# A change to a kernel

A Trainium2 kernel in raw Bass. Each change is traced through the code before it is run; then its result is given, and at the end why.

## The inputs

The reference program's inputs, by name, type and shape:

~~~text
x: float32 [2, 1024, 256]
ctx_1024: float32 [2, 77, 256]
mask_Bx1xS2_bk0: bool [2, 1, 77]
mask_BxSxS2_ik0: int32 [2, 1024, 77]
g_xattn: float32 [2]
g_ffn: float32 [2]
L0_xattn_W_out: float32 [256, 256]
L0_xattn_scale: float32 []
L0_xattn_log_C: float32 []
L0_ffn_router_w: float32 [8, 256]
L0_ffn_w1: float32 [256, 3072]
L0_ffn_w2: float32 [3072, 256]
L1_xattn_W_kv: float32 [256, 512]
L1_xattn_b_kv: float32 [512]
L1_xattn_W_q: float32 [256, 256]
L1_xattn_b_q: float32 [256]
L1_xattn_W_o: float32 [256, 256]
L1_xattn_b_o: float32 [256]
L1_ffn_U1: float32 [256, 64]
L1_ffn_V1: float32 [64, 1024]
L1_ffn_b1: float32 [1024]
L1_ffn_U2: float32 [1024, 64]
L1_ffn_V2: float32 [64, 256]
L1_ffn_b2: float32 [256]
~~~

## The kernel

This version passes the check below. Parts that the changes do not touch are left out, as marked.

~~~python
# ... lines 1 to 4 stand in the diff
F32R = mybir.dt.float32r
BF16 = mybir.dt.bfloat16
I32 = mybir.dt.int32
U8 = mybir.dt.uint8
ALU = mybir.AluOpType
ACT = mybir.ActivationFunctionType
AX = mybir.AxisListType
P = 128
B, S, E = 2, 1024, 256
H, DH = 16, 16
KEYS = 77
G = 2
HG = H // G
PAIRS = HG // 2
KM = P // 2
KL = KEYS - KM
RL = KL * HG
NC = PAIRS + 1
ROWS = KEYS * HG
T = 512
NT = T // P
NB = S // T
BL = B * NB
KE = E // P
WIDTHS = [256] * 4 + [512] * 4
NX = len(WIDTHS)
# ... lines 31 to 35 left out
RANK = 64
# ... lines 37 to 39 left out
EPS = 1e-5
CG = G * NC
SC, DEN, TURN, OUT, PRJ = (0, 1), (2, 3), 4, (5, 6), (7, 3)
# ... lines 43 to 55 stand in the diff
    return (1, 2, 0)[n % 3] if part == LAST else (1, 2, 0, 3)[n % 4]
def output_banks(part, n):
    return (5, 6) if n % 2 == 0 else (7, 3) if part == LAST or (part == FIRST and n < 5) else (4, 7)
# ... lines 59 to 62 left out
def flamingo(nc, x, ctx_rows, ctx_t, mask0, mask1, gates, logc, scale0, w_out_t, router_t, w1, w2, wk, wv, bk, bv,
             wq, bq, wo, bo, u1, v1, b1, u2, v2, b2, consts, out):
    stack = ExitStack()
    with stack:
        def sb(name, shape, dt=F32):
            return stack.enter_context(nc.sbuf_tensor(name, shape, dt))
        def sem(name):
# ... lines 70 to 76 stand in the diff
        minus_half, eps_sb = sb("minus_half", [P, NT]), sb("eps_sb", [P, NT])
        unit_raw = sb("unit_raw", [P, 2, KE + UC, UW])
        unit_h, unit_l = sb("unit_h", [P, 2, KE + UC, UW], F32R), sb("unit_l", [P, 2, KE + UC, UW], F32R)
        rt_raw, rth, rtl = sb("rt_raw", [P, KE, NX]), sb("rth", [P, KE, NX], F32R), sb("rtl", [P, KE, NX], F32R)
        w_out_sb, wo_sb = sb("w_out_sb", [P, KE, E]), sb("wo_sb", [P, KE, E])
        wqh, wql = sb("wqh", [P, KE, E], F32R), sb("wql", [P, KE, E], F32R)
        u1_sb, u2_sb, v2_sb = sb("u1_sb", [P, KE, RANK]), sb("u2_sb", [P, NF, RANK]), sb("v2_sb", [P, E])
        v1h, v1l = sb("v1h", [P, NF * P], F32R), sb("v1l", [P, NF * P], F32R)
        bk_sb, bq_sb, b1_sb = sb("bk_sb", [P, G]), sb("bq_sb", [P, G]), sb("b1_sb", [P, NF])
        bv_rows, bo_rows, b2_rows = sb("bv_rows", [P, E]), sb("bo_rows", [P, E]), sb("b2_rows", [P, E])
        gate_raw, gate = sb("gate_raw", [P, 4]), sb("gate", [P, 4])
        cap, scale_raw, scale_q = sb("cap", [P, 3]), sb("scale_raw", [P, 1]), sb("scale_q", [P, 1])
        cT = sb("cT", [P, B, KE, KEYS])
        kh, kl = sb("kh", [P, 2 * B, G, KEYS], F32R), sb("kl", [P, 2 * B, G, KEYS], F32R)
        k1 = sb("k1", [P, B, G, KEYS])
        ctx_wide_flat = sb("ctx_wide", [P, T])
        ctx_wide = ctx_wide_flat[:, 0:KE * (P + RL)].rearrange("p (k n) -> p k n", k=KE)
        mask0_sb = sb("mask0_sb", [P, B, 2], U8)
        ebias = sb("ebias", [P, B, 2])
        mbias = sb("mbias", [P, BL * NT, KEYS], BF16)
        mbT = sb("mbT", [KEYS, B * S], BF16)
        kdh, kdl = sb("kdh", [P, B, G, ROWS], F32R), sb("kdl", [P, B, G, ROWS], F32R)
        vd = sb("vd", [P, 2 * B, 2, E])
        xs = sb("xs", [P, BL * NT, E])
# ... lines 101 to 105 left out
        pr, gl = work[:], work[:, 0:4, :]
        ur, hf = work[:, 0:4, :], work[:, 4:8, :]
        wide = unit_raw[:].rearrange("p s k n -> p (s k n)")
        mask1_sb = wide[:, 0:BL * NT * KEYS].bitcast(I32).rearrange("p (t n) -> p t n", n=KEYS)
        wq_raw = wide[:, 3 * T:4 * T].rearrange("p (k n) -> p k n", k=KE)
        wide = xs[:, 2 * NT:, :].rearrange("p t n -> p (t n)")
        minus_raw, key_raw = wide[0:32, 0:G * ROWS], wide[0:KEYS, G * ROWS:(G + 1) * ROWS]
        v1_raw = work[:, 8:10, :].rearrange("p a n -> p (a n)")
# ... lines 114 to 120 stand in the diff
        hh, hl = (split[:, n].rearrange("p a g n -> p (a g) n") for n in range(2))
        ph, pl = split[:, 0, :, 0], split[:, 1, :, 0]
        mx, mxl, mxs = sb("mx", [P, NT, H]), sb("mxl", [P, NT, H]), sb("mxs", [P, NT, 2, H])
        mxT = sb("mxT", [32, 2, T], F32R)
        AT = BL * NT
        route_sb = sb("route_sb", [P, 6, AT, NX])
        rone = sb("rone", [P, 8, AT])
        comb, comb_now = sb("comb", [P, UNITS, AT]), sb("comb_now", [P, 2, AT])
        bank = stack.enter_context(nc.psum_tensor("bank", [P, 8, 512], F32))
        def tile_of(banks, t):
            return bank[:, banks[t // 2], (t % 2) * E:(t % 2 + 1) * E]
        gates_loaded, gates_ready = sem("gates_loaded"), sem("gates_ready")
        consts_loaded, context_loaded, weights_loaded = sem("consts_loaded"), sem("context_loaded"), sem("weights_loaded")
        vd_loaded, mask1_loaded = sem("vd_loaded"), sem("mask1_loaded")
        x_loaded = [sem(f"x_loaded{i}") for i in range(BL)]
        cleared, ready, pool_ready = sem("cleared"), sem("ready"), sem("pool_ready")
        keys_split, keys_act = sem("keys_split"), sem("keys_act")
        kd_ready, vd_ready = [sem(f"kd_ready{l}") for l in range(2 * B)], sem("vd_ready")
        carried, carried_pool, chain = sem("carried"), sem("carried_pool"), sem("chain")
        kv_done, kv_copied = sem("kv_done"), sem("kv_copied")
        unit_loaded = [sem("unit_loaded0"), sem("unit_loaded1")]
        unit_high, unit_low = sem("unit_high"), sem("unit_low")
        stat, aggr, vare, rstd_done, xn_done = sem("stat"), sem("aggr"), sem("vare"), sem("rstd_done"), sem("xn_done")
        turned, turned_high, turned_low = sem("turned"), sem("turned_high"), sem("turned_low")
        scored = [sem("scored0"), sem("scored1")]
# ... lines 146 to 151 stand in the diff
        added = [sem("added0"), sem("added1")]
        routed, logits, logits_turned = sem("routed"), sem("logits"), sem("logits_turned")
        odds, comb_ready = sem("odds"), sem("comb_ready")
        hidden, rectified, squared = sem("hidden"), sem("rectified"), sem("squared")
        high, low, down, mixed = sem("high"), sem("low"), sem("down"), sem("mixed")
        q_done, q_high, q_low = sem("q_done"), sem("q_high"), sem("q_low")
        rowscores, rowmax, rowrest, restmax = sem("rowscores"), sem("rowmax"), sem("rowrest"), sem("restmax")
        split_max, max_turned, max_ready = sem("split_max"), sem("max_turned"), sem("max_ready")
        biased = sem("biased")
        low1, low1_high, low1_low = sem("low1"), sem("low1_high"), sem("low1_low")
        inner, gelu_done, low2, low2_copied = sem("inner"), sem("gelu_done"), sem("low2"), sem("low2_copied")
        ffn_done, res_done = sem("ffn_done"), sem("res_done")
        stored = sem("stored")
# ... lines 165 to 197 left out
        def spread_keys(engine, b, l):
            for g in range(G):
                for dst, src in ((kdh, kh), (kdl, kl)):
# ... lines 201 to 206 left out
                    ins = engine.tensor_tensor(dst[:, b, g, PAIRS * P:ROWS].rearrange("p (k h) -> p k h", h=HG),
# ... lines 208 to 211 left out
        def _(sp):
# ... lines 213 to 217 left out
            sp.dma_start(cst[:], consts[:, 0:C_MINUS]).then_inc(consts_loaded, 16)
            for b in range(B):
                sp.dma_start(cT[:, b], ctx_t[b].rearrange("(k p) n -> p k n", p=P)).then_inc(context_loaded, 16)
            sp.dma_start(gate_raw[:], gates.partition_broadcast(P)).then_inc(gates_loaded, 16)
            sp.dma_start(cap[:, 0:1], logc.partition_broadcast(P)).then_inc(gates_loaded, 16)
            sp.dma_start(scale_raw[:], scale0.partition_broadcast(P)).then_inc(gates_loaded, 16)
            sp.wait_ge(cleared, 2)
            for b in range(B):
                for part, (k0, n, heads) in enumerate(((0, KM, 2), (KM, KL, HG))):
                    src = mask0[b, k0:k0 + n].unsqueeze(1).unsqueeze(1).to_broadcast([n, heads, 1])
                    sp.dma_start(mask0_sb[0:n * heads, b, part:part + 1], src).then_inc(context_loaded, 16)
                    src = ctx_rows[b, k0:k0 + n, :].unsqueeze(1).to_broadcast([n, heads, E])
                    sp.dma_start(vd[0:n * heads, b, part, :], src).then_inc(vd_loaded, 16)
            load_x(1)
            for dst, src in ((wk_sb, wk), (wv_sb, wv)):
                sp.dma_start(dst, src.rearrange("(k p) n -> p k n", p=P)).then_inc(weights_loaded, 16)
            sp.dma_start(bk_sb[:], bk).then_inc(weights_loaded, 16)
            sp.dma_start(bv_rows[:], bv.partition_broadcast(P)).then_inc(weights_loaded, 16)
            sp.dma_start(w_out_sb[:], w_out_t.rearrange("(k p) n -> p k n", p=P)).then_inc(weights_loaded, 16)
            sp.dma_start(mask1_sb, mask1.rearrange("b (t p) n -> p (b t) n", p=P)).then_inc(mask1_loaded, 16)
            sp.dma_start(minus_raw, consts[0:32, C_MINUS:C_KEY]).then_inc(mask1_loaded, 16)
            sp.dma_start(rt_raw[:], router_t.rearrange("(k p) n -> p k n", p=P)).then_inc(mask1_loaded, 16)
            sp.dma_start(wq_raw, wq.rearrange("(k p) n -> p k n", p=P)).then_inc(mask1_loaded, 16)
            for half in range(2):
                rs = slice(half * RANK, (half + 1) * RANK)
                sp.dma_start(v1_raw[rs], v1).then_inc(mask1_loaded, 16)
                sp.dma_start(v2_sb[rs, :], v2).then_inc(mask1_loaded, 16)
            for dst, src in ((bq_sb, bq), (b1_sb, b1)):
                sp.dma_start(dst[:], src).then_inc(mask1_loaded, 16)
            for dst, src in ((bo_rows, bo), (b2_rows, b2)):
                sp.dma_start(dst[:], src.partition_broadcast(P)).then_inc(mask1_loaded, 16)
            sp.dma_start(key_raw, consts[0:KEYS, C_KEY:C_END]).then_inc(mask1_loaded, 16)
            for dst, src in ((wo_sb, wo), (u1_sb, u1), (u2_sb, u2)):
                sp.dma_start(dst[:], src.rearrange("(k p) n -> p k n", p=P)).then_inc(mask1_loaded, 16)
            sp.wait_ge(ready, 3)
# ... lines 253 to 272 left out
        def _(pe):
# ... lines 274 to 277 left out
            def turn(s, i, k):
                if (s, i) not in order:
                    return
                pe.wait_ge(xn_done, NT * (norm_at[s, i] + 1))
                n = KE * order[s, i] + k
                if n:
                    pe.wait_ge(turned_low, n)
                if k == 0 and s == 2 and i:
                    pe.wait_ge(*((q_low, G) if i == 1 else (max_ready, i)))
                if k == 0 and s == 3:
                    pe.wait_ge(*((restmax, G * (i + 3) + 1) if i + 3 < BL else (max_ready, BL)))
                for t in range(NT):
                    ins = pe.transpose(bank[:, TURN, t * P:(t + 1) * P],
                                       xn[:, slot[s, i], t, k * P:(k + 1) * P], ident)
                ins.then_inc(turned, 1)
# ... lines 293 to 295 left out
            def scores(a, i, g, c):
                b, r = i // NB, rows_of(c)
                n = CG * i + NC * g + c
                s = bank[0:r, SC[n % 2], :]
                if n >= 2:
                    pe.wait_ge(capped if a == 0 else prob[1], n - 1)
                if a == 1 and i and n % CG == 0:
                    pe.wait_ge(max_ready, i + 1)
                if a == 1 and g == 1 and c < 2 and i + 1 < BL:
                    pe.wait_ge(rowmax, G * NT * (i + 2))
                ks = slice(P * c, P * c + r)
                if a == 0:
                    ins = split3(s, kdh[:, b, g, ks], kdl[:, b, g, ks], xTh[:, i, g, :], xTl[:, i, g, :], True, True)
                else:
                    pe.matmul(s, rows_of_key[:, ks], mbT[:, i * T:(i + 1) * T], start=True, stop=False,
                              skip_group_check=True)
                    split3(s, kdh[:, b, g, ks], kdl[:, b, g, ks], qh[:, i % 2, g, :], ql[:, i % 2, g, :], False, False)
                    ins = pe.matmul(s, minus_head[:, g, ks], mxT[:, i % 2, :], start=False, stop=True,
                                    skip_group_check=True)
                ins.then_inc(scored[a], 1)
            def weigh(a, i, g):
# ... lines 317 to 319 left out
                if i:
                    pe.wait_ge(normed[a], G * (i - 1) + g + 1)
                if i and g:
# ... lines 323 to 342 stand in the diff
                w = w_out_sb if a == 0 else wo_sb
                pe.wait_ge(normed[a], G * (i + 1))
                if i:
                    pe.wait_ge(added[a], NT * i)
                if a == 1:
                    pe.wait_ge(restmax, G * min(i + 3, BL))
                for t in range(NT):
                    for g in range(G):
                        ins = pe.matmul(tile_of(PRJ, t), at[:, g, t * P:(t + 1) * P], w[:, g, :],
                                        start=(g == 0), stop=(g == G - 1))
                    if t % 2:
                        ins.then_inc(projected[a], 1)
            def prepare_keys():
                pe.wait_ge(weights_loaded, 16 * 5)
                for b in range(B):
                    for g in range(G):
                        for k in range(KE):
                            ins = pe.matmul(bank[:, DEN[b], g * 128:g * 128 + KEYS], wk_sb[:, k, g * P:(g + 1) * P],
                                            cT[:, b, k, :], start=(k == 0), stop=(k == KE - 1))
                    ins.then_inc(kv_done, 1)
            def prepare_values(b):
                pe.wait_ge(keys_split, b + 1)
                for part, r in enumerate((P, RL)):
                    for k in range(KE):
                        ins = pe.matmul(bank[0:r, OUT[b], part * E:(part + 1) * E],
# ... lines 368 to 370 left out
            def prepare_mask(b):
                pe.wait_ge(ready, 4)
                pe.wait_ge(kv_copied, 2)
                for t in range(NB * NT):
                    ins = pe.transpose(bank[:, PRJ[b], :].bitcast(BF16)[0:KEYS, t * P:(t + 1) * P],
                                       mbias[:, b * NB * NT + t, :], ident_b[:])
                ins.then_inc(kv_done, 1)
            def attend0():
                for i in range(BL):
# ... lines 380 to 385 left out
                    if i == BL - 1:
                        pe.wait_ge(ready, 9)
                        route(0)
                    scores(0, i, 0, 2)
                    weigh(0, i - 1, 1)
                    if i == 0:
# ... lines 392 to 397 stand in the diff
                    scores(0, i, 1, 0)
                    if i == 0:
                        prepare_values(1)
                    scores(0, i, 1, 1)
                    turn(1, i - 2, 0)
                    scores(0, i, 1, 2)
                    turn(1, i - 2, 1)
                    if i == 0:
                        pe.wait_ge(kv_copied, 4)
                    weigh(0, i, 0)
                    if i == 0:
# ... lines 409 to 414 stand in the diff
                        pe.wait_ge(kv_copied, 6)
            def attend1():
                for i in range(BL):
                    last = i + 1 == BL
                    scores(1, i, 0, 0)
                    scores(1, i, 0, 1)
                    if not last:
                        queries(i + 1, 0)
                    scores(1, i, 0, 2)
                    weigh(1, i - 1, 1)
# ... lines 425 to 430 stand in the diff
                    scores(1, i, 1, 0)
                    turn(3, i - 2, 0)
                    scores(1, i, 1, 1)
                    scores(1, i, 1, 2)
                    turn(3, i - 2, 1)
# ... lines 436 to 443 stand in the diff
            def queries(i, g):
                xT_ready(2, i)
                if g or i:
                    pe.wait_ge(q_low, G * i + g)
                for k in range(KE):
                    gs = slice(g * P, (g + 1) * P)
                    ins = split3(bank[:, TURN, :], wqh[:, k, gs], wql[:, k, gs], xTh[:, i, k, :], xTl[:, i, k, :],
                                 k == 0, k == KE - 1)
                ins.then_inc(q_done, 1)
            def row_scores(i):
# ... lines 454 to 459 left out
                for g in range(G):
# ... lines 461 to 474 left out
                    for t in range(NT):
# ... lines 476 to 478 left out
                        ins = pe.matmul(o, qh[:, i % 2, g, t * P:(t + 1) * P], kdh[:, b, g, PAIRS * P:ROWS],
                                        start=False, stop=True)
                    ins.then_inc(rowrest, 1)
            def turn_max(i):
# ... lines 483 to 485 left out
                for t in range(NT):
                    ins = pe.transpose(bank[0:32, TURN, t * P:(t + 1) * P],
                                       mxs[:, t, :, :].rearrange("p a h -> p (a h)"), ident)
                ins.then_inc(max_turned, 1)
            def first_product(part, n):
                pair, c = divmod(n, UC)
                s, i = ORDER[part][pair % len(ORDER[part])]
                for k in range(KE):
                    ws = slice(c * P, (c + 1) * P)
                    ins = split3(bank[:, hidden_bank(part, n), :], unit_h[:, s, k, ws], unit_l[:, s, k, ws],
                                 xTh[:, i, k, :], xTl[:, i, k, :], k == 0, k == KE - 1)
                ins.then_inc(hidden, 1)
            def route(i):
                xT_ready(1, i if i in (0, BL - 1) else BL - 2)
                if i:
                    pe.wait_ge(odds, i)
                for k in range(KE):
                    ins = split3(bank[0:NX, TURN, :], rth[:, k, :], rtl[:, k, :], xTh[:, i, k, :], xTl[:, i, k, :],
                                 k == 0, k == KE - 1)
                ins.then_inc(routed, 1)
                pe.wait_ge(logits, i + 1)
                for t in range(NT):
                    ins = pe.transpose(bank[:, TURN, t * NX:(t + 1) * NX], lg[0:NX, t * P:(t + 1) * P],
                                       ident[0:NX, 0:NX])
                ins.then_inc(logits_turned, 1)
            def expert_step(v, part, step):
# ... lines 512 to 528 left out
                for t in range(NT):
                    ts = slice(t * P, (t + 1) * P)
                    ins = split3(tile_of(output_banks(part, pair), t), hh[:, n, ts], hl[:, n, ts],
# ... lines 532 to 534 left out
            def low_rank_in(i):
# ... lines 536 to 540 left out
                for k in range(KE):
                    xf = (xTh[:, i, k, :], xTl[:, i, k, :])
                    for m, part in enumerate(xf):
                        ins = pe.matmul(bank[k * RANK:(k + 1) * RANK, DEN[0], :], u1_sb[:, k, :], part.bitcast(F32),
                                        start=(m == 0), stop=(m == 1), skip_group_check=True)
                ins.then_inc(low1, 1)
            def low_rank_out(i):
# ... lines 548 to 554 left out
                for t in range(NT):
                    ins = pe.matmul(tile_of(PRJ, t), qq[:, i % 2, t * P:(t + 1) * P], v2_sb[:], start=True, stop=True)
                    if t % 2:
                        ins.then_inc(ffn_done, 1)
            def low_rank(i):
                for n in range(NF + 2):
# ... lines 561 to 570 left out
                    if n >= 3 and n % 2:
                        pe.wait_ge(gelu_done, NF * i + n - 1)
                        for j in (n - 3, n - 2):
                            rs = slice(RANK * (j % 2), RANK * (j % 2) + RANK)
                            ins = pe.matmul(bank[rs, OUT[i % 2], :], u2_sb[:, j, :], gl[:, j % 4, :],
                                            start=(j < 2), stop=(j >= NF - 2), skip_group_check=True)
                        ins.then_inc(low2, 1)
                    if n == 3:
                        low_rank_out(i - 1)
                    if n == 5:
                        low_rank_in(i + 1)
            pe.wait_ge(consts_loaded, 16)
# ... lines 583 to 600 stand in the diff
                expert_step(0, FIRST, step)
                if step == 3:
                    turn(1, BL - 1, 0)
                elif step == 4:
                    turn(1, BL - 1, 1)
# ... lines 606 to 625 left out
            pe.wait_ge(kd_ready[B], 1)
            pe.wait_ge(kd_ready[B + 1], 1)
            row_scores(0)
            turn_max(0)
            pe.wait_ge(max_ready, 1)
            attend1()
# ... lines 632 to 637 stand in the diff
                low_rank(i)
                if i == 0:
                    turn(3, BL - 1, 0)
                    turn(3, BL - 1, 1)
            low_rank_out(BL - 1)
        @block.scalar
        def _(act):
            def turned_high_copy(s, i, k):
                if (s, i) not in order:
                    return
                n = KE * order[s, i] + k
                act.wait_ge(turned, n + 1)
                nc.scalar.activation(xTh[:, i, k, :], bank[:, TURN, :], ACT.Copy).then_inc(turned_high, 1)
# ... lines 651 to 658 left out
            def exponent(a, i, n):
# ... lines 660 to 665 left out
                if i:
                    act.wait_ge(weighed[a], G * (i - 1) + g + 1)
                if a == 0:
                    act.wait_ge(capped, CG * i + n + 1)
                    part = c // PAIRS
                    nc.scalar.activation(pr[0:r, n, :], th[0:r, n % 2, :], ACT.Exp, scale=cap[0:r, 1:2],
                                         bias=ebias[0:r, i // NB, part:part + 1]).then_inc(prob[0], 1)
                else:
# ... lines 674 to 679 stand in the diff
                                     bias=bq_sb[:, g:g + 1]).then_inc(q_high, 1)
            def copy_max(i):
                act.wait_ge(max_turned, i + 1)
                nc.scalar.activation(mxT[:, i % 2, :], bank[0:32, TURN, :], ACT.Copy).then_inc(max_ready, 1)
            def route_odds(i):
                act.wait_ge(routed, i + 1)
                nc.scalar.activation(lg[0:NX, :], bank[0:NX, TURN, :], ACT.Copy).then_inc(logits, 1)
                act.wait_ge(logits_turned, i + 1)
                nc.scalar.activation(route_sb[:, 0, i * NT:(i + 1) * NT, :].rearrange("p t e -> p (t e)"),
                                     bank[:, TURN, 0:NT * NX], ACT.Exp, scale=-1.0).then_inc(odds, 1)
            def rectify(part, n, at_step):
                act.wait_ge(hidden, at_step)
                nc.scalar.activation(ur[:, n % 4, :], bank[:, hidden_bank(part, n), :], ACT.Relu).then_inc(rectified, 1)
            def hidden_high(part, n, at_step):
                act.wait_ge(squared, at_step)
                if part != FIRST or n >= 4:
                    act.wait_ge(down, at_step - (2 if part == LAST and STEPS <= n < SPAN else 4))
                nc.scalar.activation(hh[:, hidden_slot(part, n), :], hf[:, n % 4, :], ACT.Copy).then_inc(high, 1)
# ... lines 698 to 702 left out
            def low_rank_high(i):
# ... lines 704 to 706 left out
                nc.scalar.activation(ph[:, i % 2, :], bank[:, DEN[0], :], ACT.Copy).then_inc(low1_high, 1)
# ... lines 708 to 712 left out
            nc.scalar.mul(scale_q[:], scale_raw[:], DH ** -0.5).then_inc(gates_ready, 1)
# ... lines 714 to 717 left out
            for i in range(BL):
                for n in range(CG):
                    cap_scores(i, n)
# ... lines 721 to 726 stand in the diff
                        route_odds(0)
# ... lines 728 to 741 stand in the diff
                    turned_high_copy(1, BL - 1, 0)
                elif step == 4:
                    turned_high_copy(1, BL - 1, 1)
# ... lines 745 to 759 left out
            turned_high_copy(2, 1, 0)
            turned_high_copy(2, 1, 1)
            copy_max(0)
            for i in range(BL):
# ... lines 764 to 769 stand in the diff
                        queries_high(i + 1, n - 1)
                    if n == 7 and not last:
                        copy_max(i + 1)
                    if n >= 8:
# ... lines 774 to 781 stand in the diff
                    act.wait_ge(inner, m + 1)
                    if m >= 4:
# ... lines 784 to 854 left out
        def _(dve):
            v = nc.vector
            chained = [0]
            def link(ins):
                chained[0] += 1
                ins.then_inc(chain, 1)
                dve.wait_ge(chain, chained[0])
            def norm(s, i):
# ... lines 863 to 883 left out
                last = [m for m in norms[:n] if slot[m] == slot[s, i]]
                if last:
                    dve.wait_ge(turned, KE * (order[last[-1]] + 1))
                for t in range(NT):
                    v.tensor_scalar(xn[:, slot[s, i], t, :], xs[:, i * NT + t, :], mv[:, t, 0:1], rstd[:, t:t + 1],
                                    ALU.subtract, ALU.mult).then_inc(xn_done, 1)
            def turned_low_part(s, i, k):
                if (s, i) not in order:
                    return
# ... lines 893 to 907 stand in the diff
                if a == 1:
                    dve.wait_ge(biased, bias_at[2, i])
                for t in range(NT):
                    dve.wait_ge(projected[a], NT // 2 * i + t // 2 + 1)
                    row = xs[:, i * NT + t, :]
                    v.scalar_tensor_tensor(out=row, in0=tile_of(PRJ, t), scalar=gate[:, 2 * a:2 * a + 1], in1=row,
                                           op0=ALU.mult, op1=ALU.add).then_inc(added[a], 1)
            def square(part, n, at_step):
                dve.wait_ge(rectified, at_step)
                if part != FIRST or n >= 4:
                    dve.wait_ge(high, at_step - 4)
                    dve.wait_ge(low, at_step - 4)
                v.tensor_tensor(hf[:, n % 4, :], bank[:, hidden_bank(part, n), :], ur[:, n % 4, :],
                                ALU.mult).then_inc(squared, 1)
            def hidden_low(part, n, at_step):
                dve.wait_ge(high, at_step)
                m = hidden_slot(part, n)
                v.tensor_tensor(hl[:, m, :], hf[:, n % 4, :], hh[:, m, :].bitcast(F32), ALU.subtract).then_inc(low, 1)
            def choose(t0, t1):
# ... lines 927 to 930 left out
                m1, k1, m2, k2, den, inv, ginv, _ = (rone[:, i, tiles] for i in range(8))
# ... lines 932 to 980 left out
            def queries_low(i, g):
                dve.wait_ge(q_high, G * i + g + 1)
                v.scalar_tensor_tensor(out=ql[:, i % 2, g, :], in0=bank[:, TURN, :], scalar=bq_sb[:, g:g + 1],
                                       in1=qh[:, i % 2, g, :].bitcast(F32), op0=ALU.add,
                                       op1=ALU.subtract).then_inc(q_low, 1)
# ... lines 986 to 1026 left out
            def layer1_context():
# ... lines 1028 to 1031 left out
                v.tensor_scalar(mbias[:], mask1_sb, 0.0, MASKED, ALU.is_equal, ALU.mult).then_inc(ready, 1)
                for b in range(B):
                    dve.wait_ge(kv_done, b + 1)
                    for g in range(G):
                        link(v.tensor_scalar(k1[:, b, g, :], bank[:, DEN[b], g * 128:g * 128 + KEYS],
                                             bk_sb[:, g:g + 1], None, ALU.add))
                    link(v.tensor_copy(kh[:, B + b], k1[:, b]))
                    v.tensor_tensor(kl[:, B + b], k1[:, b], kh[:, B + b].bitcast(F32),
                                    ALU.subtract).then_inc(kv_copied, 1)
                for b in range(B):
                    dve.wait_ge(kv_done, B + b + 1)
                    link(v.tensor_tensor(vd[:, B + b, 0, :], bank[:, OUT[b], 0:E], bv_rows[:], ALU.add))
                    v.tensor_tensor(vd[0:RL, B + b, 1, :], bank[0:RL, OUT[b], E:2 * E], bv_rows[0:RL],
                                    ALU.add).then_inc(kv_copied, 1)
                    if b + 1 < B:
                        widen(b + 1)
                v.tensor_copy(rth[:], rt_raw[:]).then_inc(ready, 1)
                v.tensor_copy(wqh[:], wq_raw).then_inc(ready, 1)
# ... lines 1050 to 1057 left out
            v.memset(vd[:], 0.0).then_inc(cleared, 1)
            norm(0, 0)
            dve.wait_ge(consts_loaded, 16)
            dve.wait_ge(context_loaded, 16 * 3 * B)
            v.tensor_copy(kh[:, 0:B], cT[:]).then_inc(keys_act, 1)
            dve.wait_ge(keys_act, 1)
            v.tensor_tensor(kl[:, 0:B], cT[:], kh[:, 0:B].bitcast(F32), ALU.subtract).then_inc(keys_act, 1)
# ... lines 1065 to 1069 left out
            link(v.tensor_scalar(ebias[:], mask0_sb[:], REMOVED, cap[:, 2:3], ALU.mult, ALU.add))
            norm(0, 1)
            for i in range(BL):
                turned_low_part(0, i + 1, 0)
# ... lines 1074 to 1086 stand in the diff
                        dve.wait_ge(kv_done, 2 * B + b + 1)
                        v.tensor_copy(mbT[:, b * S:(b + 1) * S],
# ... lines 1089 to 1101 stand in the diff
            choose(0, AT - NT)
            for step in range(SPAN):
                if step:
                    prepare_hidden(0, FIRST, step)
# ... lines 1106 to 1135 left out
            turned_low_part(2, 1, 0)
            turned_low_part(2, 1, 1)
            row_max(0)
            norm(2, 2)
            for i in range(BL):
# ... lines 1141 to 1152 stand in the diff
                turned_low_part(2, i + 2, 1)
                norm(3, i - 1)
# ... lines 1155 to 1160 stand in the diff
            norm(3, BL - 1)
            for i in range(BL):
                result(i - 1)
                low_rank_low(i + 1)
                dve.wait_ge(low2, NF // 2 * (i + 1))
                v.tensor_copy(qq[:, i % 2, :], bank[:, OUT[i % 2], :]).then_inc(low2_copied, 1)
# ... lines 1167 to 1170 left out
def kernel(**inputs):
# ... lines 1172 to 1180 left out
    row = _np.arange(ROWS)
    main = row < PAIRS * P
    key_of_row = _np.where(main, row % P // 2, KM + (row - PAIRS * P) // HG)
    head_of_row = _np.where(main, row // P * 2 + row % 2, (row - PAIRS * P) % HG)
    consts = _np.zeros((P, C_END), _np.float32)
    consts[:, C_EYE:C_SAME2] = _np.eye(P)
# ... lines 1187 to 1193 stand in the diff
    consts[0:KEYS, C_KEY:C_END] = _np.arange(KEYS)[:, None] == key_of_row[None, :]
    named = {
# ... lines 1196 to 1225 left out
    for name, v in named.items():
        v = _np.ascontiguousarray(v)
        arrays[f"in_{name}"] = v
        args.append(nc.dram_tensor(f"in_{name}", v.shape, _mybir.dt.from_np(v.dtype), kind="ExternalInput").ap())
    args.append(nc.dram_tensor("out_0", (B, S, E), F32, kind="ExternalOutput").ap())
# ... lines 1231 to 1233 left out
~~~

## The check

Each version is built for the chip and then run in the instruction-level simulator with its race detector on. The run must end, and the outputs must be finite and agree with the reference within bounds. A version can fail by a data race, a semaphore race, a deadlock, NaN or inf, wrong values, a read of memory that it has not written, or a refusal by the build. The simulator fills memory that was never written with NaN and refuses most reads of bytes that still belong to an earlier tile.

## Change 1, to the kernel above

~~~diff
--- before.py
+++ after.py
@@ -1,4 +1,5 @@
 from contextlib import ExitStack
+import numpy as np
 import concourse.bass as bass
 from concourse import mybir
 F32 = mybir.dt.float32
@@ -43,13 +44,12 @@
 FIRST, MIDDLE, LAST = range(3)
 SPAN = 2 * STEPS
 AHEAD = 3
-ORDER = [[(0, 0), (0, 1), (0, 2), (1, 0), (0, 3), (1, 1), (1, 2), (1, 3)],
+ORDER = [[(0, 0), (0, 1), (1, 0), (0, 2), (0, 3), (1, 1), (1, 2), (1, 3)],
          [(s, i) for s in range(2) for i in range(BL)]]
-ORDER.append(ORDER[FIRST])
+ORDER.append([(0, 0), (0, 1), (0, 2), (1, 0), (0, 3), (1, 1), (1, 2), (1, 3)])
 FREED = UC * (1 + max(n for n, (s, i) in enumerate(ORDER[FIRST]) if s == 0))
-C_EYE, C_SAME2, C_SAME8, C_HEAD, C_RANK, C_MINUS, C_KEY, C_END = (
-    0, P, P + 32, 2 * P + 32, 2 * P + 32 + HG, 2 * P + 32 + 2 * HG, 2 * P + 32 + 2 * HG + G * ROWS,
-    2 * P + 32 + 2 * HG + (G + 1) * ROWS)
+C_EYE, C_SAME2, C_SAME8, C_HEAD, C_RANK, C_SUM2, C_SUM8, C_MINUS, C_KEY, C_END = (
+    int(n) for n in np.cumsum([0, P, 32, P, HG, HG, 32 + HG - 2, 32, G * ROWS, ROWS]))
 def hidden_bank(part, n):
     if part == FIRST and n < SPAN:
         return n % 3
@@ -70,7 +70,8 @@
             return stack.enter_context(nc.semaphore(name))
         cst = sb("cst", [P, C_MINUS])
         ident, same2, same8 = cst[:, 0:P], cst[:, C_SAME2:C_SAME8], cst[:, C_SAME8:C_HEAD]
-        head_of_feature, rank_of_expert = cst[:, C_HEAD:C_RANK], cst[:, C_RANK:C_MINUS]
+        head_of_feature, rank_of_expert = cst[:, C_HEAD:C_RANK], cst[:, C_RANK:C_SUM2]
+        sum2, sum8 = cst[:, C_SUM2:C_SUM8], cst[:, C_SUM8:C_MINUS]
         minus_head = sb("minus_head", [32, G, ROWS], F32R)
         rows_of_key = sb("rows_of_key", [KEYS, ROWS], BF16)
         ident_b = sb("ident_b", [P, P], BF16)
@@ -114,7 +115,7 @@
         th = sb("th", [P, 2, T])
         qq = th
         lg = ctx_wide_flat
-        at = sb("at", [P, G, T])
+        at, inv_sb = sb("at", [P, G, T]), sb("inv_sb", [P, P])
         wk_sb, wv_sb = (xn[:, 1, g * KE:(g + 1) * KE, :] for g in range(G))
         split = sb("split", [P, 2, 2, G, T], F32R)
         qh, ql = split[:, 0], split[:, 1]
@@ -146,6 +147,8 @@
         capped = sem("capped")
         prob = [sem("prob0"), sem("prob1")]
         weighed = [sem("weighed0"), sem("weighed1")]
+        spreaded = [sem("spreaded0"), sem("spreaded1")]
+        weighed_copied = [sem("weighed_copied0"), sem("weighed_copied1")]
         inverse = [sem("inverse0"), sem("inverse1")]
         normed = [sem("normed0"), sem("normed1")]
         projected = [sem("projected0"), sem("projected1")]
@@ -323,20 +326,31 @@
                     pe.wait_ge(added[a], NT * i)
                 if (i, g) == (0, 0):
                     pe.wait_ge(vd_ready, 4 * (a + 1))
-                for v in (True, False):
-                    o = bank[:, (OUT if v else DEN)[g], :]
-                    if v:
-                        pe.wait_ge(prob[a], CG * i + NC * g + PAIRS)
-                    for c in range(PAIRS):
-                        ps = slice(32 * c, 32 * c + 32)
-                        w = vd[:, B * a + b, 0, g * P + 32 * c:g * P + 32 * c + 32] if v else same2
-                        pe.matmul(o[ps], w, pr[:, NC * g + c, :], start=True, stop=False, skip_group_check=True)
+                pe.wait_ge(prob[a], CG * i + NC * g + PAIRS)
+                for c in range(PAIRS):
+                    ps = slice(32 * c, 32 * c + 32)
+                    pe.matmul(bank[ps, OUT[g], :], vd[:, B * a + b, 0, g * P + 32 * c:g * P + 32 * c + 32],
+                              pr[:, NC * g + c, :], start=True, stop=False, skip_group_check=True)
+                for c in range(PAIRS):
+                    for t in range(NT):
+                        pe.matmul(bank[32 * t:32 * t + 32, DEN[g], 0:P], sum2[:, HG - 2 - 2 * c:HG - 2 - 2 * c + 32],
+                                  pr[:, NC * g + c, t * P:(t + 1) * P], start=(c == 0), stop=False,
+                                  skip_group_check=True)
                 pe.wait_ge(prob[a], CG * i + NC * (g + 1))
-                for v in (True, False):
-                    w = vd[0:RL, B * a + b, 1, g * P:(g + 1) * P] if v else same8[0:RL]
-                    ins = pe.matmul(bank[:, (OUT if v else DEN)[g], :], w, pr[0:RL, NC * g + PAIRS, :],
-                                    start=False, stop=True, skip_group_check=True)
-                ins.then_inc(weighed[a], 1)
+                for t in range(NT):
+                    pe.matmul(bank[32 * t:32 * t + 32, DEN[g], 0:P], sum8[0:RL],
+                              pr[0:RL, NC * g + PAIRS, t * P:(t + 1) * P], start=False, stop=True,
+                              skip_group_check=True)
+                pe.matmul(bank[:, OUT[g], :], vd[0:RL, B * a + b, 1, g * P:(g + 1) * P], pr[0:RL, NC * g + PAIRS, :],
+                          start=False, stop=True, skip_group_check=True).then_inc(weighed[a], 1)
+            def spread(a, i, g):
+                if i < 0:
+                    return
+                pe.wait_ge(inverse[a], G * i + g + 1)
+                for t in range(NT):
+                    ins = pe.matmul(bank[:, DEN[g], t * P:(t + 1) * P], same8[32 * t:32 * t + HG, :],
+                                    inv_sb[32 * t:32 * t + HG, :], start=True, stop=True)
+                ins.then_inc(spreaded[a], 1)
             def project(a, i):
                 if i < 0:
                     return
@@ -392,6 +406,7 @@
                         prepare_keys()
                     scores(0, i, 0, 3)
                     turn(0, i + 1, 1)
+                    spread(0, i - 1, 1)
                     scores(0, i, 0, 4)
                     if i == 0:
                         prepare_values(0)
@@ -409,6 +424,7 @@
                         for b in range(B):
                             prepare_mask(b)
                     scores(0, i, 1, 3)
+                    spread(0, i, 0)
                     project(0, i - 1)
                     scores(0, i, 1, 4)
                     if i == 0:
@@ -425,6 +441,7 @@
                     if not last:
                         queries(i + 1, 1)
                     scores(1, i, 0, 3)
+                    spread(1, i - 1, 1)
                     scores(1, i, 0, 4)
                     if not last:
                         row_scores(i + 1)
@@ -436,8 +453,9 @@
                     weigh(1, i, 0)
                     if not last:
                         turn_max(i + 1)
+                    scores(1, i, 1, 3)
+                    spread(1, i, 0)
                     project(1, i - 1)
-                    scores(1, i, 1, 3)
                     turn(2, i + 2, 0)
                     scores(1, i, 1, 4)
                     turn(2, i + 2, 1)
@@ -583,18 +601,19 @@
             turn(0, 0, 0)
             turn(0, 0, 1)
             attend0()
-            turn(1, BL - 2, 0)
             pe.wait_ge(unit_low, 1)
             pe.wait_ge(prob[0], CG * BL - 1)
             first_product(FIRST, 0)
-            turn(1, BL - 2, 1)
             weigh(0, BL - 1, 1)
-            route(1)
             first_product(FIRST, 1)
-            route(2)
+            spread(0, BL - 1, 1)
             pe.wait_ge(normed[0], G * BL - 1)
             first_product(FIRST, 2)
             project(0, BL - 1)
+            turn(1, BL - 2, 0)
+            turn(1, BL - 2, 1)
+            route(1)
+            route(2)
             for step in range(SPAN):
                 if step == UC:
                     pe.wait_ge(added[0], NT * BL)
@@ -632,6 +651,7 @@
             turn(3, BL - 2, 0)
             turn(3, BL - 2, 1)
             weigh(1, BL - 1, 1)
+            spread(1, BL - 1, 1)
             low_rank_in(0)
             project(1, BL - 1)
             for i in range(BL):
@@ -674,6 +694,13 @@
                     act.wait_ge(scored[1], CG * i + n + 1)
                     nc.scalar.activation(pr[0:r, n, :], bank[0:r, SC[n % 2], :], ACT.Exp,
                                          scale=DH ** -0.5).then_inc(prob[1], 1)
+            def copy_weighed(a, i, g):
+                if i < 0:
+                    return
+                act.wait_ge(weighed[a], G * i + g + 1)
+                if i:
+                    act.wait_ge(projected[a], NT // 2 * i)
+                nc.scalar.activation(at[:, g, :], bank[:, OUT[g], :], ACT.Copy).then_inc(weighed_copied[a], 1)
             def queries_high(i, g):
                 act.wait_ge(q_done, G * i + g + 1)
                 nc.scalar.activation(qh[:, i % 2, g, :], bank[:, TURN, :], ACT.Identity,
@@ -721,6 +748,10 @@
                     if (i, n) == (0, 9):
                         act.wait_ge(ready, 10)
                     exponent(0, i, n - 1)
+                    if n == 3:
+                        copy_weighed(0, i - 1, 1)
+                    if n == 8:
+                        copy_weighed(0, i, 0)
                     if n in (2, 4):
                         turned_high_copy(0, i + 1, n // 2 - 1)
                     if (i, n) == (BL - 1, 1):
@@ -728,14 +759,15 @@
                     if n in (7, 8):
                         turned_high_copy(1, i - 2, n - 7)
             exponent(0, BL - 1, CG - 1)
-            turned_high_copy(1, BL - 2, 0)
             act.wait_ge(weighed[0], G * BL - 1)
             rectify(FIRST, 0, 1)
+            copy_weighed(0, BL - 1, 1)
+            rectify(FIRST, 1, 2)
+            hidden_high(FIRST, 0, 1)
+            turned_high_copy(1, BL - 2, 0)
             turned_high_copy(1, BL - 2, 1)
             route_odds(1)
-            rectify(FIRST, 1, 2)
             route_odds(2)
-            hidden_high(FIRST, 0, 1)
             for step in range(SPAN):
                 expert_step(0, FIRST, step)
                 if step == 3:
@@ -764,6 +796,10 @@
                 last = i + 1 == BL
                 for n in range(CG):
                     exponent(1, i, n)
+                    if n == 3:
+                        copy_weighed(1, i - 1, 1)
+                    if n == 8:
+                        copy_weighed(1, i, 0)
                     if n in (5, 6):
                         turned_high_copy(3, i - 2, n - 5)
                     if n in (1, 2) and not last:
@@ -774,8 +810,8 @@
                         turned_high_copy(2, i + 2, n - 8)
             turned_high_copy(3, BL - 2, 0)
             turned_high_copy(3, BL - 2, 1)
+            copy_weighed(1, BL - 1, 1)
             low_rank_high(0)
-            act.wait_ge(weighed[1], G * BL)
             for i in range(BL):
                 for n in range(NF):
                     m = NF * i + n
@@ -893,15 +929,19 @@
                 dve.wait_ge(turned_high, KE * order[s, i] + k + 1)
                 v.tensor_tensor(xTl[:, i, k, :], bank[:, TURN, :], xTh[:, i, k, :].bitcast(F32),
                                 ALU.subtract).then_inc(turned_low, 1)
+            def invert(a, i, g):
+                if i < 0:
+                    return
+                dve.wait_ge(weighed[a], G * i + g + 1)
+                if a or i or g:
+                    dve.wait_ge(*((spreaded[a], G * i + g) if i or g else (spreaded[0], G * BL)))
+                v.reciprocal(inv_sb[:], bank[:, DEN[g], 0:P]).then_inc(inverse[a], 1)
             def normalise(a, i, g):
                 if i < 0:
                     return
-                dve.wait_ge(weighed[a], G * i + g + 1)
-                if i:
-                    dve.wait_ge(projected[a], NT // 2 * i)
-                v.reciprocal(at[:, g, :], bank[:, DEN[g], :]).then_inc(inverse[a], 1)
-                dve.wait_ge(inverse[a], G * i + g + 1)
-                v.tensor_tensor(at[:, g, :], bank[:, OUT[g], :], at[:, g, :], ALU.mult).then_inc(normed[a], 1)
+                dve.wait_ge(spreaded[a], G * i + g + 1)
+                dve.wait_ge(weighed_copied[a], G * i + g + 1)
+                v.tensor_tensor(at[:, g, :], at[:, g, :], bank[:, DEN[g], :], ALU.mult).then_inc(normed[a], 1)
             def add(a, i):
                 if i < 0:
                     return
@@ -1074,13 +1114,15 @@
                 if i == 0:
                     dve.wait_ge(weights_loaded, 16 * 5)
                     widen(0)
+                invert(0, i - 1, 1)
+                turned_low_part(0, i + 1, 1)
                 normalise(0, i - 1, 1)
-                turned_low_part(0, i + 1, 1)
                 if i == 0:
                     layer1_context()
                 norm(0, i + 2)
                 turned_low_part(1, i - 2, 0)
                 turned_low_part(1, i - 2, 1)
+                invert(0, i, 0)
                 normalise(0, i, 0)
                 if i == 0:
                     for b in range(B):
@@ -1089,13 +1131,14 @@
                                       bank[0:KEYS, PRJ[b], :].bitcast(BF16)).then_inc(kv_copied, 1)
                 add(0, i - 1)
                 norm(1, i - 1)
+            invert(0, BL - 1, 1)
+            square(FIRST, 0, 1)
+            normalise(0, BL - 1, 1)
+            dve.sem_inc(mixed, 2 * NT)
+            square(FIRST, 1, 2)
+            hidden_low(FIRST, 0, 1)
             turned_low_part(1, BL - 2, 0)
             turned_low_part(1, BL - 2, 1)
-            normalise(0, BL - 1, 1)
-            dve.sem_inc(mixed, 2 * NT)
-            square(FIRST, 0, 1)
-            square(FIRST, 1, 2)
-            hidden_low(FIRST, 0, 1)
             prepare_hidden(0, FIRST, 0)
             add(0, BL - 1)
             norm(1, BL - 1)
@@ -1141,12 +1184,15 @@
                 last = i + 1 == BL
                 if not last:
                     queries_low(i + 1, 0)
+                invert(1, i - 1, 1)
+                if not last:
+                    queries_low(i + 1, 1)
                 normalise(1, i - 1, 1)
                 if not last:
-                    queries_low(i + 1, 1)
                     row_max(i + 1)
                 turned_low_part(3, i - 2, 0)
                 turned_low_part(3, i - 2, 1)
+                invert(1, i, 0)
                 normalise(1, i, 0)
                 turned_low_part(2, i + 2, 0)
                 add(1, i - 1)
@@ -1155,6 +1201,7 @@
                 norm(2, i + 3)
             turned_low_part(3, BL - 2, 0)
             turned_low_part(3, BL - 2, 1)
+            invert(1, BL - 1, 1)
             normalise(1, BL - 1, 1)
             low_rank_low(0)
             add(1, BL - 1)
@@ -1187,7 +1234,9 @@
     consts[:, C_SAME2:C_SAME8] = (r[:, None] % 2) == (_np.arange(32)[None, :] // DH)
     consts[:, C_SAME8:C_HEAD] = (r[:, None] % HG) == (r[None, :] // DH)
     consts[:, C_HEAD:C_RANK] = (r[:, None] // DH) == _np.arange(HG)[None, :]
-    consts[:, C_RANK:C_MINUS] = NX - _np.arange(NX)
+    consts[:, C_RANK:C_SUM2] = NX - _np.arange(NX)
+    consts[:, C_SUM2:C_SUM8] = (_np.arange(32 + HG - 2)[None, :] + 2 - r[:, None] % 2) % HG == 0
+    consts[:, C_SUM8:C_MINUS] = (_np.arange(32)[None, :] % HG) == (r[:, None] % HG)
     for g in range(G):
         consts[0:32, C_MINUS + g * ROWS:C_MINUS + (g + 1) * ROWS] = \
             -((_np.arange(32)[:, None] % H) == (g * HG + head_of_row[None, :])).astype(_np.float32)
~~~

### Trace

1. Hunks in diff order.
- Imports numpy. `ORDER[FIRST]` swaps its third and fourth entries; the LAST order keeps the old list. The constant columns are rebuilt with `C_SUM2`, `C_SUM8`.
- `cst` views `sum2`, `sum8`; new SBUF `inv_sb` [128,128].
- Semaphores `spreaded`, `weighed_copied`.
- `weigh`: denominators go to four 32-partition blocks, columns 0:128 of bank `DEN[g]`. New PE `spread`.
- PE sequences in both attention loops and their tails; the turns and routes move after `project(0, BL-1)`.
- ACT `copy_weighed` moves `OUT[g]` into `at`; one `weighed[1]` wait is removed.
- DVE `invert` and a new `normalise`, reordered in loops and tails.
- Host rows for the two new tables.

2. Columns. With HG=8 the cumsum gives 0,128,160,288,296,304,342,374, then C_KEY and C_END. `sum2` is 38 wide; its window for c is 6-2c to 38-2c, so 6:38 at c=0 and 0:32 at c=3: in bounds. In the window, column j holds one when (j+8-2c-r%2)%8==0, so j%8 = 2c+r%2, the head named by `head_of_row`. `sum8` gives j%8 = r%8, matching the leftover rows. `consts[:, 0:C_MINUS]` loads all of it and PE waits on `consts_loaded`. Values agree.

3. Denominators in PSUM. For t=0..3 the output is partitions 32t..32t+31. c=0 starts each quadrant separately and c=1..3 plus `sum8` accumulate there. The Trainium skill's PSUM page says a start clears bank × written quadrants only, so t=1 does not disturb t=0. All 128 partitions of columns 0:128 are written before `v.reciprocal(inv_sb[:], bank[:, DEN[g], 0:P])`. No unwritten read arises.

4. `spread`: `same8[32t:32t+8, :]` has one at r//16 = (32t+h)%8 = h, so partition r receives the inverse of head r//16 for tokens of block t. t=0 overwrites columns 0:128, after `inverse` proves the reciprocal read them. Operand bases 0, 32, 64, 96 are legal and match on both operands. Could the four matmuls collide? They have K=8, lie in four different row tiles, and write one bank and the same quadrants. The PSUM page says such writes from different row tiles raise a collision, and only PE queue order separates them here. The earlier matmuls printed all use operands that start at row tile 0. Whether the race detector models overlap inside TensorE is not shown; this stays open as a hardware-rule hazard.

5. Reuse of `inv_sb`. `invert(0,0,0)` waits for nothing old; (0,0,1) waits `spreaded[0]`≥1; (0,3,1) waits ≥7; (1,0,0) waits `spreaded[0]`≥8. `spread` increments once per call, 8 per layer. Every overwrite follows the last read.

6. Reuse of `at`. `copy_weighed(a,i,g)` waits `projected[a]`≥2i, and `project` adds two per call, so project(i-1) has read `at`. At a=1,i=0 that wait is absent; `weighed[1]`≥1 comes from a PE matmul behind project(0,3), and matmuls complete in order. `normalise` waits both `spreaded` and `weighed_copied`. `OUT[g]` is rewritten after `normed`≥2(i-1)+g+1, itself after the ACT copy. Closed.

7. Bank 3 is `DEN[1]` and `PRJ[1]`. weigh(a,i,1) waits `added`≥4i, spread(i,1) follows it, and project(i) waits `normed`≥2(i+1). In trip 0, prepare_mask also uses bank 3, and `kv_copied`≥6 precedes the next weigh. `row_scores` banks are in omitted lines; `normalise` still precedes `row_max` on DVE.

8. Deadlock, layer 0, middle trip i=2. PE: scores 3, turn(0,3,1), spread(1,1), scores 4. DVE: invert(1,1), then the low part of turn(0,3,1), then normalise. ACT copies that high part at n=4, which needs scores 4, which needs spread, which needs only invert. Invert comes first, so the loop opens. Later ACT n=8 needs scores(1,3), placed before spread(2,0), and copy(2,0) waits project(1), which needs normed≥4 and added≥4, both from earlier DVE work. Trip 0 skips spread(-1) and invert(-1) together.

9. Layer 1, trip 2: queries_low(3,0), invert(1,1), queries_low(3,1), normalise. PE runs weigh(1,1), queries(3,1), scores 3, spread(1,1) in that order. The moved scores(1,3) precedes spread(2,0), so ACT n=8 can reach its copy. project(1) needs `restmax`≥8, which row_max(3) supplies earlier on DVE. No cycle.

10. Layer 0 tail. PE: product 0, weigh(3,1), product 1, spread(3,1), `normed`≥7, product 2 in bank 2, project(3), turns, routes. ACT: rectify 0 after `weighed`≥7, copy(3,1), rectify 1, high 0, turned copies, odds 1 and 2. DVE: invert, square 0, normalise, square 1, low 0, turned lows. Square 0 needs rectified≥1, before the ACT copy; high 0 needs squared≥1, earlier on DVE. `hf` slot 0 is `work[4]`, freed by weighed 7; slot 1 is `work[5]`, behind invert's weighed≥8. Project(3) needs added≥12, from add(0,2) in the last trip. All orders meet.

11. Did moving the turns uncover an `xTh` read? Product 2 reads i=1 if UC is 2. `normed`≥7 comes from a DVE instruction behind turned_low_part(1,1,1), so it is complete. Token block 2 is now the fourth pair, later than its delayed turn.

12. `ORDER`: s=1 first occurs at pair 2 instead of 3. `FREED` keeps maximum index 4. The waits for the second unit and its split are in omitted lines, so that timing cannot be settled here.

13. Layer 1 tail: the removed ACT wait on `weighed[1]`≥8 is repeated in `copy_weighed(1,3,1)`, before `low_rank_high`. PE runs spread(3,1) into bank 3 while low_rank_in uses bank 2. `project` waits normed≥8. Safe.

14. Operands: the ACT copy reads PSUM into SBUF fp32; the DVE multiply has one PSUM input. Growth is 512+280 bytes per partition, which is small.

15. The forecast is a pass. The riskiest new access is the reuse of bank `DEN[g]` by `spread`, closed between engines by `pe.wait_ge(inverse[a], G * i + g + 1)` and by the `spreaded` wait in `normalise`. The remaining doubts are row tiles sharing one bank, which would be a bank conflict, and the hidden unit timing.

Verdict before the run: it passes the check (chance of passing: 72 in 100).

### Result

The version failed with a data race.

~~~text
PsumBankConflict: PSUM bank conflict (core 0): PE WRITE(bank) and the earlier PE WRITE(bank) both use PSUM bank 2, partitions 0-31, and nothing orders them: the earlier instruction is PE instruction #101 and engine PE is only synchronized with PE instructions through #81. PSUM collision: two Tensor Engine matmuls from different row tiles (stationary operands at SBUF partitions 0 and 32, tiling mode 32x128) write the same PSUM bank quadrant (partitions 0-127 and 0-127) without ordering. The PE array runs different row tiles of one tiling mode concurrently; on trn2 this is NRT error 1004 (PSUM_COLLISION) at 4 or more fp32 columns per matmul and silently wrong sums at 1-2 columns.
Prior Instruction I-280 :  PE Matmult wait:S[inverse0]>=1 out=[dt.float32@bank_set+1024:[[4096, 128], [1, 128]]] in=[dt.float32@inv_sb_set:[[128, 8], [1, 128]], dt.float32@cst_set+160:[[374, 8], [1, 128]]] start_tensor_calc=True stop_tensor_calc=True tile_size=(32, 128) tile_position=(0, 0) 
Current Instruction I-281 :  PE Matmult out=[dt.float32@bank_set+1152:[[4096, 128], [1, 128]]] in=[dt.float32@inv_sb_set+4096:[[128, 8], [1, 128]], dt.float32@cst_set+12128:[[374, 8], [1, 128]]] start_tensor_calc=True stop_tensor_calc=True tile_size=(32, 128) tile_position=(32, 0) 
~~~

## Trying a fix

Step 4 left this open. In `spread`, #101 (I-280 or I-281; the pair is `tile_position` (0, 0) and (32, 0)) shows t=0 and t=1 writing bank 2, `DEN[0]`, unordered. Each matmul must complete before the next starts; PE waits supply that and keep the compact reciprocal.

~~~diff
--- before.py
+++ after.py
@@ -349,7 +349,8 @@
                 pe.wait_ge(inverse[a], G * i + g + 1)
                 for t in range(NT):
-                    ins = pe.matmul(bank[:, DEN[g], t * P:(t + 1) * P], same8[32 * t:32 * t + HG, :],
-                                    inv_sb[32 * t:32 * t + HG, :], start=True, stop=True)
-                ins.then_inc(spreaded[a], 1)
+                    if t:
+                        pe.wait_ge(spreaded[a], NT * (G * i + g) + t)
+                    pe.matmul(bank[:, DEN[g], t * P:(t + 1) * P], same8[32 * t:32 * t + HG, :],
+                              inv_sb[32 * t:32 * t + HG, :], start=True, stop=True).then_inc(spreaded[a], 1)
             def project(a, i):
                 if i < 0:
@@ -935,10 +936,10 @@
                 dve.wait_ge(weighed[a], G * i + g + 1)
                 if a or i or g:
-                    dve.wait_ge(*((spreaded[a], G * i + g) if i or g else (spreaded[0], G * BL)))
+                    dve.wait_ge(*((spreaded[a], NT * (G * i + g)) if i or g else (spreaded[0], NT * G * BL)))
                 v.reciprocal(inv_sb[:], bank[:, DEN[g], 0:P]).then_inc(inverse[a], 1)
             def normalise(a, i, g):
                 if i < 0:
                     return
-                dve.wait_ge(spreaded[a], G * i + g + 1)
+                dve.wait_ge(spreaded[a], NT * (G * i + g + 1))
                 dve.wait_ge(weighed_copied[a], G * i + g + 1)
                 v.tensor_tensor(at[:, g, :], at[:, g, :], bank[:, DEN[g], :], ALU.mult).then_inc(normed[a], 1)
~~~

Every matmul of `spread` now increments `spreaded[a]`, and t=1, 2 and 3 each wait for the one before, so no two row tiles write the bank unordered. The DVE waits scale by `NT`; the count ends at 32 per layer. The next call is ordered through `inverse`. The new PE waits depend only on earlier matmuls, so they add no cycle. The remaining risk is the left-out unit timing behind `ORDER` and the moved tails. Chance of passing: 77 in 100.

The patched version deadlocked.

~~~text
DeadlockException: Deadlock detected!
simulate(): machine quiescent with 24 timeline(s) still parked — deadlock:
  Core 0: ACT waits for PE, PE waits for DVE, DVE waits for ACT.
  The program has branches, so an instruction said to be still to come may never run.
  Core 0: ACT is stuck at I-3283 (Activation, kernel.py:704): projected0 (Sem153) is 2 and must be >= 4. PE I-567 (Matmult, kernel.py:366) would add 1, but comes 8 instructions after I-555, where PE is stuck; 5 more instructions would add to it.
  Core 0: PE is stuck at I-555 (Matmult, kernel.py:353): inverse0 (Sem149) is 4 and must be >= 5. DVE I-4380 (Reciprocal, kernel.py:939) would add 1, but comes 2 instructions after I-4377, where DVE is stuck; 3 more i
~~~

### A second try, on top of the first

The bank conflict is gone; a deadlock that it hid now shows. ACT is at trip i=2, n=8, in `copy_weighed(0, 2, 0)`, which needs `projected0` at 4, so `project(0, 1)`. PE reaches that only after `spread(0, 2, 0)`, which needs `inverse0` at 5 from `invert(0, 2, 0)`. DVE reaches that after `turned_low_part(1, 0, 1)`, two instructions ahead, judging by the printed order; the message is cut before its wait. That part needs `turned_high_copy(1, 0, 1)`, which ACT issues behind the copy, still at n=8. Step 8 weighed the copy against `project` but not this turn. The repair puts the copy after the turned copy. Layer 1 has its block 3 copies at n=5 and 6, before its copy, and stays.

~~~diff
--- before.py
+++ after.py
@@ -752,6 +752,4 @@
                     if n == 3:
                         copy_weighed(0, i - 1, 1)
-                    if n == 8:
-                        copy_weighed(0, i, 0)
                     if n in (2, 4):
                         turned_high_copy(0, i + 1, n // 2 - 1)
@@ -760,4 +758,6 @@
                     if n in (7, 8):
                         turned_high_copy(1, i - 2, n - 7)
+                    if n == 8:
+                        copy_weighed(0, i, 0)
             exponent(0, BL - 1, CG - 1)
             act.wait_ge(weighed[0], G * BL - 1)
~~~

ACT now hands DVE the second turned half before it waits for `projected0`. DVE then reaches `invert(0, i, 0)`, PE passes `spread(0, i, 0)` and `project(0, i - 1)`, and the copy can run. The turn itself stands before `weigh(0, i, 0)` on PE, so it needs nothing from the copy. No count changes. Trip 3 takes the same order. The remaining risk lies in parts not yet reached: the layer 0 tail, the left-out unit waits under the new `ORDER`, and `row_scores`. Chance of passing: 77 in 100.

The patched version passed the check.

The second run confirms both repairs together: the bank conflict stayed gone and the deadlock cleared. The patched version was not run on a chip. The patch cures both faults by real order, and gives up the overlap of the four matmuls in `spread` and the early place of layer 0's group 0 copy. The printed lines show no other place to mend. The message's #101, which the first try left as one of two, is I-280, the earlier instruction.

## Why change 1 failed

The rule stands on the Trainium skill's PSUM page: different row tiles may not access one bank at the same time, and software must order them. Queue order alone does not, and disjoint columns do not help. Before the change the denominators never passed through `inv_sb`, so no such matmuls existed.

A chip would be harmed too: the page measured error 1004 at 4 or more fp32 columns, and each matmul here has 128.

The second fault has its own rule: an engine that stops at a wait also holds back its later instructions, and those may be what the awaited engine needs. Before the change the wait that keeps `at` until `project` has read it stood in `normalise` on DVE, and `add` on DVE waited on `projected` too. `project(0, i - 1)` did not stand behind an inversion of trip i, and no printed ACT line of the loop waited on it.

The trace in hindsight. Step 4 reached the place and the rule, then left the point open. It wrote "Whether the race detector models overlap inside TensorE is not shown; this stays open as a hardware-rule hazard", treating a measured chip error as a question about the checker.

Step 15 then ranked it as a doubt under a pass, and named `pe.wait_ge(inverse[a], G * i + g + 1)` as the closing line. That wait stands once, before the first matmul; it orders DVE against PE and nothing among the four.

Step 8 took the right trip, i=2, but traced the turn of block 0 only. For the copy at n=8 it wrote that `project` needs "normed≥4 and added≥4, both from earlier DVE work". It left out that PE reaches `project(0, 1)` only through `spread(0, 2, 0)`, and that the inversion there follows both low parts of block 1's turn. The second of those waits for an ACT copy queued behind the blocked one.

Step 3 holds for `weigh`: its blocks differ in output quadrant and start at row tile 0. The growth of 512+280 bytes in step 14 holds as well. Step 5's counts hold for the failing version; in the patched version each is four times as large.

To carry over. When a change slices the contraction rows of successive matmuls so that they start in different row tiles, check whether two of them write the same PSUM bank and quadrant. If they do, run in one tiling mode, and nothing but queue order separates them, it is a collision, even at disjoint columns. When a change also gives an engine a new wait, list what that engine issues behind it, and check that none of it is needed to reach the awaited increment.
